# A change to a kernel

A Trainium2 kernel in raw Bass. Each change is traced through the code before it is run; then its result is given, and at the end why.

## The inputs

The reference program's inputs, by name, type and shape:

~~~text
x: float32 [3125, 256]
src: int32 [50000]
dst: int32 [50000]
edge_type_20: int32 [50000]
edge_type_8: int32 [50000]
edge_weight1: float32 [50000, 1]
node_type_4: int32 [3125]
L0_gnn_weight: float32 [20, 256, 256]
L1_gnn_W: float32 [256, 256]
L1_gnn_M: float32 [256, 256]
L2_gnn_k_linears: float32 [4, 256, 256]
L2_gnn_q_linears: float32 [4, 256, 256]
L2_gnn_v_linears: float32 [4, 256, 256]
L2_gnn_a_linears: float32 [4, 256, 256]
L2_gnn_relation_att: float32 [8, 4, 64, 64]
L2_gnn_relation_msg: float32 [8, 4, 64, 64]
L2_gnn_relation_pri: float32 [8, 4]
L2_gnn_skip: float32 [4]
L3_gnn_W: float32 [2, 256, 256]
L3_gnn_b: float32 [2, 256]
L3_gnn_resW: float32 [256, 256]
L3_gnn_resb: float32 [256]
~~~

## The kernel

This version passes the check below. Parts that the changes do not touch are left out, as marked.

~~~python
from contextlib import ExitStack
import concourse.bass as bass
from concourse import mybir
F32 = mybir.dt.float32
I32 = mybir.dt.int32
BF16 = mybir.dt.bfloat16
I16 = mybir.dt.int16
U16 = mybir.dt.uint16
ALU = mybir.AluOpType
ACT = mybir.ActivationFunctionType
AX = mybir.AxisListType
P = 128
NODES = 3125
EDGES = 50000
D = 256
# ... lines 16 to 22 left out
NT = -(-NODES // P)
# ... lines 24 to 31 left out
WINDOWS = NT + 1
# ... lines 33 to 49 left out
def sems(ctx, nc, stage, *names):
    return [ctx.enter_context(nc.semaphore(f"{stage}_{n}")) for n in names]
def bank(m, b, lo, hi):
    return m.ps[:, b, lo:hi]
def constants(nc, m):
    with ExitStack() as ctx:
        made, used = sems(ctx, nc, "const", "made", "used")
        m.spent = [made, used]
        block = ctx.enter_context(nc.Block())
        @block.gpsimd
        def _(pool):
            nc.gpsimd.iota(m.iota_i[:, :], [[1, P]], base=0, channel_multiplier=0).then_inc(made, 1)
            nc.gpsimd.iota(m.iota_p[:, :], [[1, 1]], base=0, channel_multiplier=1).then_inc(made, 1)
        @block.vector
        def _(dve):
            dve.wait_ge(made, 2)
            nc.vector.tensor_copy(m.cols[:, :], m.iota_i[:, :]).then_inc(used, 1)
            nc.vector.tensor_copy(m.rowid[:, :], m.iota_p[:, :]).then_inc(used, 1)
            nc.vector.memset(m.ones[:, :], 1.0).then_inc(used, 1)
            nc.vector.memset(m.eps[:, :], EPS).then_inc(used, 1)
            dve.wait_ge(used, 2)
            nc.vector.tensor_scalar(m.ident[:, :], m.cols[:, :], m.rowid[:, :], None, ALU.is_equal)
            nc.vector.tensor_scalar(m.lower[:, :], m.cols[:, :], m.rowid[:, :], None, ALU.is_gt)
class NodeSort:
    def __init__(self, ctx, nc, m, a):
# ... lines 75 to 84 left out
        (self.zeroed, self.types_in, self.counted, self.totals, self.grouped, self.spread) = sems(
            ctx, nc, "node", "zeroed", "types_in", "counted", "totals", "grouped", "spread")
        m.spent += [self.zeroed, self.types_in, self.counted, self.totals, self.grouped, self.spread]
# ... lines 88 to 139 left out
        first, after, held, base, skew, jump = (self.edge_f[:, k, :] for k in range(6))
# ... lines 141 to 172 left out
def sort_and_relation_table(nc, m, a):
    with ExitStack() as ctx:
# ... lines 175 to 201 left out
        (inputs, edges_in, x_in, x_zero, w_in, chain, counted, totals, weighed, placed, slots_ready,
         rec_zero, rec_ready, xs_ready, turned, xt_ready, product, emptied) = sems(
# ... lines 204 to 208 left out
        stored = sems(ctx, nc, "sort", "stored0", "stored1")
        m.spent += (inputs, edges_in, x_in, x_zero, w_in, chain, counted, totals, weighed, placed, slots_ready,
                      rec_zero, rec_ready, xs_ready, turned, xt_ready, product, emptied,
                      *stored)
        block = ctx.enter_context(nc.Block())
# ... lines 214 to 221 left out
        def _(sp):
            sp.dma_start(dst_i[:, :], a.dst).then_inc(edges_in, 16)
            sp.dma_start(src_i[:, :], a.src).then_inc(inputs, 16)
            sp.dma_start(r20_i[:, :], a.rel20).then_inc(inputs, 16)
            sp.dma_start(r8_i[:, :], a.rel8).then_inc(inputs, 16)
            sp.dma_start(weight[:, :], a.weight).then_inc(inputs, 16)
            nodes.sync(sp)
            sp.wait_ge(x_zero, 1)
            sp.dma_start(m.x[:, 0:NT - 1, :], a.x[0:(NT - 1) * P, :].rearrange("(t p) d -> p t d", p=P)).then_inc(x_in, 16)
            sp.dma_start(m.x[0:LAST, NT - 1, :], a.x[(NT - 1) * P:NODES, :]).then_inc(x_in, 16)
            for r in range(RELS20):
                sp.dma_start(w20[:, :, r * D:(r + 1) * D], a.w20[r].rearrange("(k p) d -> p k d", p=P)).then_inc(w_in, 16)
            def store(t, h):
                sp.dma_start(table[t * P:(t + 1) * P, h * half:(h + 1) * half], tb[:, h, :]).then_inc(stored[h], 16)
            for t in range(NT):
                for h in (0, 1):
                    sp.wait_ge(emptied, t * GROUPS20 + (h + 1) * HG)
                    store(t, h)
            sent = [sum(min(BURST, EJ - g * BURST) for g in range(b, -(-EJ // BURST), 2)) for b in (0, 1)]
            for h in (0, 1):
                sp.wait_ge(stored[h], 16 * NT)
                sp.wait_ge(scattered[h], 16 * sent[h])
        @block.gpsimd
        def _(pool):
            nc.gpsimd.memset(rec[:, :, :], 0.0).then_inc(rec_zero, 1)
            pool.wait_ge(rec_ready, 5)
            pool.wait_ge(slots_ready, 1)
            for j in range(EJ):
                b = j // BURST % 2
                if j % BURST == 0 and j >= 2 * BURST:
                    pool.wait_ge(scattered[b], 16 * bursts_before(j)[b])
                pool.indirect_dma_start(
                    out=m.records, out_offset=bass.IndirectOffsetOnAxis(ap=slots[:, j:j + 1], axis=0),
                    in_=rec[:, j, :], in_offset=None).then_inc(scattered[b], 16)
        @block.scalar
        def _(act):
# ... lines 258 to 267 left out
            def node_tile(t, first, last):
# ... lines 269 to 275 left out
                for g in range(GROUPS20):
                    if not first and g % HG == 0:
                        act.wait_ge(stored[g // HG], t * 16)
# ... lines 279 to 314 left out
        def _(dve):
# ... lines 316 to 362 left out
            W = WINDOWS
# ... lines 364 to 402 left out
def clear_spent(sp, m):
    for s in m.spent:
        sp.sem_clear(s)
    m.spent = []
def reload_records(nc, m):
    with ExitStack() as ctx:
        back, blank = sems(ctx, nc, "sorted", "records_back", "blank")
        block = ctx.enter_context(nc.Block())
        @block.sync
        def _(sp):
            clear_spent(sp, m)
            m.spent += [back, blank]
            sp.dma_start(m.rec[:, 0:USED, :], m.records.rearrange("(p t) f -> p t f", p=P)).then_inc(back, 16)
        @block.vector
        def _(dve):
            nc.vector.memset(m.rec[:, USED:TILES, :], 0.0).then_inc(blank, 1)
            dve.wait_ge(blank, 1)
            nc.vector.memset(m.rec[:, USED:TILES, F_DST], NO_DST).then_inc(blank, 1)
        @block.scalar
        def _(act):
            act.wait_ge(blank, 2)
            act.wait_ge(back, 16)
            for k, field in enumerate((F_ROW20, F_SRC)):
                nc.scalar.activation(m.rows_i[:, k, :], m.rec[:, :, field], ACT.Copy)
ROWS20, ROWS1, ROWS8 = range(3)
I_SLOT, I_NEED, I_WIN = range(3)
def edge_buffers(ctx, nc, m, stage):
    m.g = ctx.enter_context(nc.sbuf_tensor(f"{stage}_g", [P, 2 * RING, ACCW], F32))
    m.onehot = ctx.enter_context(nc.sbuf_tensor(f"{stage}_onehot", [P, 2 * UNROLL, P], F32))
    m.arrived, m.released = sems(ctx, nc, stage, "arrived", "released")
    m.spent += [m.arrived, m.released]
# ... lines 434 to 496 left out
class ItemColumns:
    PARTS = [(b, min(P, TILES - b * P)) for b in range(-(-TILES // P))]
    def __init__(self, ctx, nc, m):
# ... lines 500 to 502 left out
        self.turned, self.copied, self.placed, self.picks, self.found, self.lowered, self.ready = sems(
            ctx, nc, "columns", "turned", "copied", "placed", "picks", "found", "lowered", "ready")
        m.spent += [self.turned, self.copied, self.placed, self.picks, self.found, self.lowered, self.ready]
# ... lines 506 to 535 left out
    def vector(self, dve):
        m, nc = self.m, self.nc
        nc.vector.tensor_scalar(m.tile_key[:, :], m.rec[:, :, F_DST], float(P), m.rowid[:, :], ALU.mult, ALU.add)
        nc.vector.memset(m.dst_s[:, USED:TILES], NO_DST)
        dve.wait_ge(self.placed, 1)
        for b, n in self.PARTS:
            ins = nc.vector.tensor_scalar(m.pick[0:n, b, :], m.ps[0:n, 6, 0:2 * ITEMS], float(-b * P), m.rowid[0:n, :],
                                          ALU.add, ALU.is_equal)
        ins.then_inc(self.picks, 1)
        dve.wait_ge(self.found, 1)
        dve.wait_ge(self.lowered, 1)
        nc.vector.tensor_tensor(m.near[:, :], bank(m, 4, 0, 2 * ITEMS), m.low[:, :], ALU.subtract).then_inc(self.ready, 1)
        dve.wait_ge(self.ready, 2)
class TileSort:
    def __init__(self, ctx, nc, m, stage, first, count):
# ... lines 551 to 555 left out
        self.spread, self.ranked, self.permed, self.settled, self.kept = sems(
            ctx, nc, stage, "key_spread", "ranked", "permed", "settled", "settled_kept")
        m.spent += [self.spread, self.ranked, self.permed, self.settled, self.kept]
# ... lines 559 to 573 left out
    def vector(self, dve, i):
        m, nc = self.m, self.nc
        if i < self.count:
            t = self.first + i
            dve.wait_ge(self.spread, i + 1)
            if i >= 4:
                dve.wait_ge(self.permed, i - 3)
            if i >= 2:
                dve.wait_ge(self.ranked, i - 1)
            nc.vector.tensor_scalar(self.junk[:, i % 2, :], bank(m, self.SPREAD[i % 3], 0, P), m.tile_key[:, t:t + 1], 0.0,
                                    ALU.is_lt, ALU.add, accum_out=self.rank[:, i % 4:i % 4 + 1]).then_inc(self.ranked, 1)
        k = i - 1
        if 0 <= k < self.count:
            dve.wait_ge(self.ranked, k + 1)
            if k >= 4:
                dve.wait_ge(self.settled, k - 3)
            nc.vector.tensor_scalar(self.perm[:, k % 4, :], m.cols[:, :], self.rank[:, k % 4:k % 4 + 1], None,
                                    ALU.is_equal).then_inc(self.permed, 1)
# ... lines 592 to 598 left out
class SortedColumns:
    PART = 2 * ITEMS // 4
    TURN, FIND, MOVE, TURN_BACK, REPEAT = 180, 184, 187, 190, 190
    def __init__(self, ctx, nc, m, sorter):
# ... lines 603 to 606 left out
        self.turned, self.copied, self.found, self.moved, self.rows_turned, self.rows_copied, self.stored = sems(
            ctx, nc, "sorted_cols", "turned", "copied", "found", "moved", "rows_turned", "rows_copied", "stored")
        m.spent += [self.turned, self.copied, self.found, self.moved, self.rows_turned, self.rows_copied, self.stored]
# ... lines 610 to 628 left out
    def vector(self, dve, i):
        m, nc = self.m, self.nc
        if i == self.MOVE:
            dve.wait_ge(self.found, 1)
            nc.vector.tensor_tensor(m.near_s[:, :], bank(m, 5, 0, 2 * ITEMS), m.low[:, :], ALU.subtract).then_inc(self.moved, 1)
        if i == self.REPEAT:
            dve.wait_ge(self.moved, 1)
            nc.vector.tensor_copy(m.near_rep[:, :].rearrange("p (c h) -> p c h", h=HEADS),
                                  m.near_s[:, :].rearrange("p (c o) -> p c o", o=1).to_broadcast([P, 2 * ITEMS, HEADS]))
    def scalar(self, act):
# ... lines 639 to 650 left out
        for b in range(4):
            nc.scalar.dma_start(m.dst_rows[b * n * P:(b + 1) * n * P].rearrange("(t e) -> t e", e=P),
                                self.rows[0:n, b, :]).then_inc(self.stored, 16)
        act.wait_ge(self.stored, 64)
class SelfTerm:
    EVERY, AFTER, BANK = 6, 3, 3
    def __init__(self, ctx, nc, m, stage, weight, bias):
        self.nc, self.m, self.weight, self.bias = nc, m, weight, bias
        self.w = ctx.enter_context(nc.sbuf_tensor(f"{stage}_self_w", [P, 2, D], F32))
        self.weights_in, self.product, self.kept = sems(ctx, nc, stage, "self_weights_in", "self_product", "self_kept")
        m.spent += [self.weights_in, self.product, self.kept]
# ... lines 662 to 676 left out
    def vector(self, dve, i):
        t = self.tile(i - 1)
        if t is not None:
            m, nc = self.m, self.nc
            dve.wait_ge(self.product, t + 1)
            if self.bias is None:
                nc.vector.tensor_copy(m.q[:, t, :], bank(m, self.BANK, 0, D)).then_inc(self.kept, 1)
            else:
                nc.vector.tensor_tensor(m.q[:, t, :], self.bias, bank(m, self.BANK, 0, D), ALU.add).then_inc(self.kept, 1)
def aggregate_edges(nc, m, stage, table, rows, weighted=False, count=False, first=False, sorts=None, own=None, bias=None):
    BANKS = 3
    width = D + 1 if count else D
    with ExitStack() as ctx:
        edge_buffers(ctx, nc, m, stage)
        multiplied, onehot_ready, added, blank = sems(ctx, nc, stage, "multiplied", "onehot_ready", "added", "blank")
        m.spent += [multiplied, onehot_ready, added, blank]
        before = ItemColumns(ctx, nc, m) if first else None
# ... lines 694 to 696 left out
        block = ctx.enter_context(nc.Block())
        @block.gpsimd
        def _(pool):
            gather_all(pool, m, table, rows)
        @block.sync
        def _(sp):
            if self_term:
                self_term.load(sp)
            relay_pairs(sp, m, multiplied, UNROLL)
        @block.scalar
        def _(act):
            if before:
                before.scalar(act)
            if sorter:
                sorter.scalar(act)
            if columns:
                columns.scalar(act)
# ... lines 714 to 747 left out
        def _(dve):
            if before:
                before.vector(dve)
            if first:
                nc.vector.memset(m.acc[:, :, :], 0.0).then_inc(blank, 1)
# ... lines 753 to 770 left out
            def add(i):
                acc = window(m.acc, regs.win(i), 0, width)
                dve.wait_ge(multiplied, i + (UNROLL + 1))
                dve.wait_ge(added, i + UNROLL)
                nc.vector.tensor_tensor(acc, acc, bank(m, i % BANKS, 0, width), ALU.add).then_inc(added, 1)
# ... lines 776 to 788 left out
def attention_scores(nc, m):
# ... lines 790 to 792 left out
    with ExitStack() as ctx:
# ... lines 794 to 809 left out
        (spread_ready, q_spread, multiplied, scored, zeroed, near_turned, near_copied, stepped, gapped, score_turned,
         run_ready, top_ready, top_turned, topx_ready, apart_ready, onehot_ready, best_spread, absent_ready, best_ready,
         maxed) = sems(
# ... lines 813 to 815 left out
        loaded = sems(ctx, nc, "score", *(f"loaded{k}" for k in range(SPREADS // 2)))
        m.spent += [spread_ready, q_spread, multiplied, scored, zeroed, near_turned, near_copied, stepped, gapped,
                    score_turned, run_ready, top_ready, top_turned, topx_ready, apart_ready, onehot_ready, best_spread,
                    absent_ready, best_ready, maxed, *loaded]
        block = ctx.enter_context(nc.Block())
# ... lines 821 to 827 left out
        def _(sp):
            relay_pairs(sp, m, multiplied, UNROLL)
        @block.gpsimd
        def _(pool):
            gather_all(pool, m, m.table8k[0:ROWS * RELS8, :], ROWS8)
# ... lines 833 to 883 left out
        def _(act):
# ... lines 885 to 887 left out
            for i in range(total):
# ... lines 889 to 917 left out
                if 0 <= k < ITEMS:
                    s = k % UNROLL
                    act.wait_ge(apart_ready, k + 1)
                    nc.scalar.activation(m.onehot[:, 2 * s:2 * s + 2, :], apart[:, s, :, :], ACT.Relu, bias=m.ones[:, 0:1],
# ... lines 922 to 1014 left out
def attention_sum(nc, m):
    with ExitStack() as ctx:
# ... lines 1017 to 1023 left out
        (spread_ready, onehot_ready, max_spread, diff_ready, exp_ready, by_act, by_dve, multiplied, added) = sems(
            ctx, nc, "sum", "spread_ready", "onehot_ready", "max_spread", "diff_ready", "exp_ready",
            "by_act", "by_dve", "multiplied", "added")
        loaded = sems(ctx, nc, "sum", *(f"loaded{k}" for k in range(SPREADS // 2)))
        block = ctx.enter_context(nc.Block())
        ACT_HEADS = (2, 3)
        @block.sync
        def _(sp):
            relay_pairs(sp, m, multiplied, UNROLL)
        @block.gpsimd
        def _(pool):
            gather_all(pool, m, m.table8v[0:ROWS * RELS8, :], ROWS8)
# ... lines 1036 to 1085 left out
        def _(dve):
# ... lines 1087 to 1117 left out
            def add(i):
                acc = window(m.acc, regs.win(i))
                dve.wait_ge(multiplied, i + (UNROLL + 1))
                dve.wait_ge(added, i + UNROLL)
                nc.vector.tensor_tensor(acc, acc, bank(m, 4 + i % UNROLL, 0, ACCW), ALU.add).then_inc(added, 1)
# ... lines 1123 to 1133 left out
def layer_norm(nc, m, stage, prepare, out):
    with ExitStack() as ctx:
        chain, stats_ready, root_ready = sems(ctx, nc, stage, "norm_chain", "norm_stats", "norm_root")
        m.spent += [chain, stats_ready, root_ready]
        block = ctx.enter_context(nc.Block())
        @block.vector
        def _(dve):
            steps = [0]
            def step(ins):
                steps[0] += 1
                ins.then_inc(chain, 1)
                dve.wait_ge(chain, steps[0])
            prepare(step)
            for t in range(NT):
                step_or_none = nc.vector.bn_stats(m.stats[:, t, :], m.acc[:, t, 0:D])
            step(step_or_none)
            for t in range(NT):
                last = nc.vector.bn_aggr(m.mv[:, t, :], m.stats[:, t, :])
            last.then_inc(stats_ready, 1)
            dve.wait_ge(root_ready, 1)
            step(nc.vector.reciprocal(m.rstd[:, :], m.std[:, :]))
            for t in range(NT):
                nc.vector.tensor_scalar(out[:, t, 0:D], m.acc[:, t, 0:D], m.mv[:, t, 0:1], m.rstd[:, t:t + 1],
                                        ALU.subtract, ALU.mult)
        @block.scalar
        def _(act):
            act.wait_ge(stats_ready, 1)
            nc.scalar.activation(m.std[:, :], m.mv[:, :, 1], ACT.Sqrt, bias=m.eps[:, :], scale=1.0).then_inc(root_ready, 1)
class TileNorm:
    def __init__(self, ctx, nc, m, stage):
        self.nc, self.m = nc, m
        self.summed, self.stats_ready, self.merged, self.rooted, self.inverted, self.normed = sems(
            ctx, nc, stage, "norm_summed", "norm_stats", "norm_merged", "norm_rooted", "norm_inverted", "normed")
        m.spent += [self.summed, self.stats_ready, self.merged, self.rooted, self.inverted, self.normed]
    def gather_stats(self, dve, t):
        if 0 <= t < NT:
            dve.wait_ge(self.summed, t + 1)
            self.nc.vector.bn_stats(self.m.stats[:, t, :], self.m.acc[:, t, 0:D]).then_inc(self.stats_ready, 1)
# ... lines 1172 to 1175 left out
    def root(self, act, t):
        if 0 <= t < NT:
            act.wait_ge(self.merged, t + 1)
            self.nc.scalar.activation(self.m.std[:, t:t + 1], self.m.mv[:, t, 1:2], ACT.Sqrt, bias=self.m.eps[:, :],
                                      scale=1.0).then_inc(self.rooted, 1)
# ... lines 1181 to 1184 left out
    def norm(self, dve, t, out):
        if 0 <= t < NT:
            dve.wait_ge(self.inverted, t + 1)
            self.nc.vector.tensor_scalar(out[:, t, 0:D], self.m.acc[:, t, 0:D], self.m.mv[:, t, 0:1],
                                         self.m.rstd[:, t:t + 1], ALU.subtract, ALU.mult).then_inc(self.normed, 1)
    def vector(self, dve, i, out):
        self.norm(dve, i - 5, out)
        self.invert(dve, i - 4)
        self.merge(dve, i - 2)
        self.gather_stats(dve, i - 1)
class Projection:
    SLOTS = 4
    def __init__(self, ctx, nc, m, stage, weight, table, scale, turns, products):
# ... lines 1198 to 1202 left out
        self.weights_in, self.turned, self.xt_ready, self.product, self.tb_ready = sems(
            ctx, nc, stage, "weights_in", "turned", "xt_ready", "product", "tb_ready")
        self.stored = sems(ctx, nc, stage, *(f"stored{k}" for k in range(self.SLOTS)))
        m.spent += [self.weights_in, self.turned, self.xt_ready, self.product, self.tb_ready, *self.stored]
    def load(self, sp):
        sp.dma_start(self.w[:, :, :], self.weight.rearrange("(k p) d -> p k d", p=P)).then_inc(self.weights_in, 16)
    def store(self, sp, t):
        sp.wait_ge(self.tb_ready, t + 1)
        sp.dma_start(self.table[t * P:(t + 1) * P, :], self.tb[:, t % self.SLOTS, :]).then_inc(self.stored[t % self.SLOTS], 16)
    def stored_all(self, sp):
        for k in range(self.SLOTS):
            sp.wait_ge(self.stored[k], 16 * len(range(k, NT, self.SLOTS)))
# ... lines 1215 to 1218 left out
                pe.wait_ge(self.xt_ready, t - len(self.turns) + 1)
            for k in (0, 1):
                mm = pe.transpose(bank(self.m, self.turns[t % len(self.turns)], k * P, (k + 1) * P),
                                  src[:, t, k * P:(k + 1) * P], self.m.ident[:, :])
            mm.then_inc(self.turned, 1)
    def keep_turned(self, act, t):
        if 0 <= t < NT:
            act.wait_ge(self.turned, t + 1)
            self.nc.scalar.activation(self.m.xt[:, t, :, :], bank(self.m, self.turns[t % len(self.turns)], 0, D)
                                      .rearrange("p (k n) -> p k n", k=2), ACT.Copy).then_inc(self.xt_ready, 1)
    def multiply(self, pe, t):
        if 0 <= t < NT:
            if t == 0:
                pe.wait_ge(self.weights_in, 16)
            pe.wait_ge(self.xt_ready, t + 1)
            if t >= len(self.products):
                pe.wait_ge(self.tb_ready, t - len(self.products) + 1)
            for k in (0, 1):
                mm = pe.matmul(bank(self.m, self.products[t % len(self.products)], 0, D), self.m.xt[:, t, k, :],
                               self.w[:, k, :], start=(k == 0), stop=(k == 1))
            mm.then_inc(self.product, 1)
    def to_rows(self, act, t, kept=None):
        if 0 <= t < NT:
            if t >= self.SLOTS:
                act.wait_ge(self.stored[t % self.SLOTS], 16 * (t // self.SLOTS))
                if kept is not None:
                    act.wait_ge(kept, t - self.SLOTS + 1)
            act.wait_ge(self.product, t + 1)
            rows = bank(self.m, self.products[t % len(self.products)], 0, D)
            if self.scale is None:
                ins = self.nc.scalar.activation(self.tb[:, t % self.SLOTS, :], rows, ACT.Copy)
            else:
                ins = self.nc.scalar.activation(self.tb[:, t % self.SLOTS, :], rows, ACT.Copy, scale=self.scale[:, t:t + 1])
            ins.then_inc(self.tb_ready, 1)
def first_layer_nodes(nc, m, a):
    with ExitStack() as ctx:
        norm = TileNorm(ctx, nc, m, "rel")
        rows = Projection(ctx, nc, m, "conv", a.m1, m.table1, None, (0, 1, 2), (3, 4, 5))
        marks_back, = sems(ctx, nc, "marks", "marks_back")
        m.spent += [marks_back]
        block = ctx.enter_context(nc.Block())
# ... lines 1260 to 1265 stand in the diff
        @block.sync
        def _(sp):
            rows.load(sp)
            for t in range(NT):
                rows.store(sp, t)
            sp.wait_ge(m.marked, 16 * NT)
            with nc.allow_non_contiguous_dma(reason="two numbers per node"):
                sp.dma_start(m.marks[:, :, :], m.sorted_marks.rearrange("(t p) f -> p t f", p=P)).then_inc(marks_back, 16)
            rows.stored_all(sp)
            sp.wait_ge(marks_back, 16)
        @block.tensor
        def _(pe):
            for i in range(NT + 1):
                rows.turn(pe, i, m.x, norm.normed)
                rows.multiply(pe, i - 1)
        @block.scalar
        def _(act):
            for i in range(NT + 9):
                norm.root(act, i - 3)
                rows.keep_turned(act, i - 6)
# ... lines 1286 to 1296 stand in the diff
                                                   ALU.add).then_inc(norm.summed, 1)
            nc.vector.memset(m.acc[:, NT, :], 0.0)
def hidden_nodes(nc, m, a, h):
    with ExitStack() as ctx:
        rows = Projection(ctx, nc, m, "gcn1", a.w3[1], m.table1, m.dis, (0, 1, 2), (3, 4, 5))
        summed, cut, kept = sems(ctx, nc, "gcn1", "summed", "cut", "kept")
        m.spent += [summed, cut, kept]
        block = ctx.enter_context(nc.Block())
        @block.sync
        def _(sp):
            rows.load(sp)
            for t in range(NT):
                rows.store(sp, t)
            rows.stored_all(sp)
        @block.tensor
        def _(pe):
            for i in range(NT + 1):
                rows.turn(pe, i, h, cut)
                rows.multiply(pe, i - 1)
        @block.scalar
        def _(act):
            for i in range(NT + 2):
                rows.keep_turned(act, i)
                rows.to_rows(act, i - 2, kept)
        @block.vector
        def _(dve):
            for i in range(NT + 4):
                if i < NT:
                    nc.vector.scalar_tensor_tensor(h[:, i, :], m.acc[:, i, 0:D], m.dis[:, i:i + 1], m.q[:, i, :], ALU.mult,
                                                   ALU.add).then_inc(summed, 1)
                if 1 <= i <= NT:
                    dve.wait_ge(summed, i)
                    nc.vector.tensor_scalar(h[:, i - 1, :], h[:, i - 1, :], 0.0, None, ALU.max).then_inc(cut, 1)
                t = i - 4
                if 0 <= t < NT:
                    dve.wait_ge(rows.tb_ready, t + 1)
                    nc.vector.tensor_copy(m.acc[:, t, 0:D], rows.tb[:, t % rows.SLOTS, :]).then_inc(kept, 1)
# ... lines 1334 to 1341 stand in the diff
            for t in range(NT):
                n = min(P, NODES - t * P)
                sp.wait_ge(norm.normed, t + 1)
                sp.dma_start(out[t * P:t * P + n, :], h[0:n, t, :]).then_inc(stored, 16)
            sp.wait_ge(stored, 16 * NT)
# ... lines 1347 to 1361 stand in the diff
def attention_tables(nc, m, a):
    with ExitStack() as ctx:
        def sb(name, shape, dt=F32):
            return ctx.enter_context(nc.sbuf_tensor(name, shape, dt))
        w = sb("w_kvq", [P, 2, NTYPES, 3 * D])
        xs = sb("xs5", [P, NT, D])
        xc = sb("xc5", [P, 2, D])
        xt = sb("xt5", [P, 2, 2, P])
        kv = sb("kv5", [P, 2, 2 * D])
        kvt = sb("kvt5", [P, 2, 4, P])
        qs = sb("qs5", [P, 2, D])
        rel = sb("rel", [P, 2, 2, RELS8 * DK])
        att = sb("att", [DK, 2, RELS8, P])
        pri = sb("pri", [P, RELS8 * HEADS])
        tb = sb("tb5", [P, 2, RELS8, D])
        flat = sb("flat5", [NT, 2, P])
        into = sb("into5", [P, 4, GROUPS])
        into_i = sb("into_i", [P, GROUPS], I32)
        norm = TileNorm(ctx, nc, m, "conv")
        (weights_in, rel_in, chain, dis_summed, dis_rooted, joined, back0, back1, back2, back3, back4, marks_turned,
         marks_flat, marks_found, into_ready, rel_ready, picked, turned, xt_ready, typed, kv_ready, q_ready, kv_turned, kvt_ready,
         product, even, odd, att_turned, q_stored) = sems(
            ctx, nc, "att", "weights_in", "rel_in", "chain", "dis_summed", "dis_rooted", "joined", "back0", "back1",
            "back2", "back3", "back4", "marks_turned", "marks_flat", "marks_found", "into_ready", "rel_ready", "picked", "turned",
            "xt_ready", "typed", "kv_ready", "q_ready", "kv_turned", "kvt_ready", "product", "even", "odd", "att_turned",
            "q_stored")
        placed, stored, q_slots = m.placed, m.stored, m.q_slots
        back = [back0, back1, back2, back3, back4]
        m.spent += [weights_in, rel_in, chain, dis_summed, dis_rooted, joined, *back, marks_turned, marks_flat,
                    marks_found, into_ready, rel_ready, picked, turned, xt_ready, typed, kv_ready, q_ready, kv_turned, kvt_ready,
                    product, even, odd, att_turned, q_stored]
        block = ctx.enter_context(nc.Block())
        tables = [m.table8k.rearrange("(n r) d -> n (r d)", r=RELS8), m.table8v.rearrange("(n r) d -> n (r d)", r=RELS8)]
        PART = NT // 5
        G = GROUPS
        @block.sync
        def _(sp):
            for j, src in enumerate((a.k_lin, a.v_lin, a.q_lin)):
                for ty in range(NTYPES):
                    sp.dma_start(w[:, :, ty, j * D:(j + 1) * D], src[ty].rearrange("(k p) d -> p k d", p=P)).then_inc(weights_in, 16)
            for h in range(HEADS):
                o = (h % 2) * DK
                sp.dma_start(att[:, h // 2, :, o:o + DK], a.rel_att[:, h, :, :].rearrange("r d e -> d r e")).then_inc(rel_in, 16)
                sp.dma_start(rel[o:o + DK, 1, h // 2, :].rearrange("p (r e) -> p r e", r=RELS8),
                             a.rel_msg[:, h, :, :].rearrange("r d e -> d r e")).then_inc(rel_in, 16)
            sp.dma_start(pri[:, :], a.pri.rearrange("(o r) h -> o (r h)", o=1).to_broadcast([P, RELS8 * HEADS])).then_inc(rel_in, 16)
            for k, v in enumerate((a.b[0], a.b[1], a.resb)):
                sp.dma_start(m.bias[:, k, :], v.rearrange("(o n) -> o n", o=1).to_broadcast([P, D])).then_inc(m.bias_in, 16)
            sp.wait_ge(placed, 16 * NT)
            for part in range(5):
                sp.dma_start(xs[:, part * PART:(part + 1) * PART, :], m.sorted_x[part * PART * P:(part + 1) * PART * P, :]
                             .rearrange("(t p) d -> p t d", p=P)).then_inc(back[part], 16)
            for b in (0, 1):
                sp.wait_ge(q_slots[b], 16 * (G // 2))
            sp.dma_start(m.q[:, 0:NT, :], m.q_rows[0:ROWS, :].rearrange("(t p) d -> p t d", p=P)).then_inc(q_stored, 16)
            sp.wait_ge(q_stored, 16)
            for j in (0, 1):
                sp.wait_ge(stored[j], 16 * G)
            sp.wait_ge(m.bias_in, 48)
        @block.gpsimd
# ... lines 1422 to 1427 stand in the diff
            pool.wait_ge(into_ready, 1)
            for i in range(G):
                where = bass.IndirectOffsetOnAxis(ap=into_i[:, i:i + 1], axis=0)
                pool.wait_ge(q_ready, i + 1)
                pool.indirect_dma_start(out=m.q_rows, out_offset=where, in_=qs[:, i % 2, :],
                                        in_offset=None).then_inc(q_slots[i % 2], 16)
                for j in (0, 1):
                    pool.wait_ge(even, 4 * i + 2 * j + 2)
                    pool.wait_ge(odd, 4 * i + 2 * j + 2)
                    pool.indirect_dma_start(out=tables[j], out_offset=where,
                                            in_=tb[:, j, :, :].rearrange("p r d -> p (r d)"),
                                            in_offset=None).then_inc(stored[j], 16)
        @block.tensor
        def _(pe):
            for f in (0, 1):
                mm = pe.transpose(m.ps[0:NT, 0, f * P:(f + 1) * P], m.marks[:, :, f], m.ident[:, :])
            mm.then_inc(marks_turned, 1)
            pe.wait_ge(rel_in, 16 * 9)
            for hh in (0, 1):
                for r in range(RELS8):
                    mm = pe.transpose(bank(m, 4 + hh, r * DK, (r + 1) * DK), att[:, hh, r, :], m.ident[0:DK, 0:DK])
            mm.then_inc(att_turned, 1)
            pe.wait_ge(marks_flat, 1)
            for f in (0, 1):
                mm = pe.matmul(bank(m, 1, f * G, (f + 1) * G), flat[:, f, :], m.group_pick[0:NT, :], start=True, stop=True)
            mm.then_inc(marks_found, 1)
            regs = [pe.alloc_register(f"group_kind{k}") for k in range(3)]
            def load(i):
                pe.load([regs[i % 3]], m.groups[0:1, i, 1:2])
            def turn(i):
                pe.wait_ge(picked, i + 1)
                if i >= 1:
                    pe.wait_ge(xt_ready, i)
                for k in (0, 1):
                    mm = pe.transpose(bank(m, 0, k * P, (k + 1) * P), xc[:, i % 2, k * P:(k + 1) * P], m.ident[:, :])
                mm.then_inc(turned, 1)
            def by_type(i):
                kind = pe.snap(regs[i % 3], min_val=0, max_val=NTYPES - 1)
                pe.wait_ge(xt_ready, i + 1)
                if i >= 1:
                    pe.wait_ge(kv_ready, i)
                    pe.wait_ge(q_ready, i)
# ... lines 1470 to 1510 left out
        def to_table(eng, copy, i, half, done):
            for g in range(half, 8, 2):
                j, h = g // HEADS, g % HEADS
                if i >= 1:
                    eng.wait_ge(stored[j], i * 16)
# ... lines 1516 to 1518 left out
        def _(act):
# ... lines 1520 to 1522 left out
            act.wait_ge(marks_turned, 1)
            copy(flat[:, :, :], m.ps[0:NT, 0, 0:2 * P].rearrange("p (f n) -> p f n", f=2)).then_inc(marks_flat, 1)
            for t in range(NT):
                norm.root(act, t)
            regs = [act.alloc_register(f"group_tile{k}") for k in range(3)]
            def load(i):
                if i < G:
                    act.load([regs[i % 3]], m.groups[0:1, i, 0:1])
            def pick(i):
                if i < G:
                    if i >= 2:
                        act.wait_ge(turned, i - 1)
                    copy(xc[:, i % 2, :], window(xs, act.snap(regs[i % 3], min_val=0, max_val=NT - 1))).then_inc(picked, 1)
            for i in range(3):
                load(i)
            for b in range(5):
                act.wait_ge(back[b], 16)
            pick(0)
            pick(1)
            for i in range(G):
                pick(i + 2)
                load(i + 3)
                act.wait_ge(typed, i + 1)
                if i >= 2:
                    act.wait_ge(kv_turned, i - 1)
                copy(kv[:, i % 2, :], bank(m, 1, 0, 512)).then_inc(kv_ready, 1)
                act.wait_ge(kv_turned, i + 1)
                if i >= 2:
                    act.wait_ge(product, 8 * (i - 1))
                copy(kvt[:, i % 2, :, :], bank(m, 3, 0, 512).rearrange("p (c n) -> p c n", c=4)).then_inc(kvt_ready, 1)
                to_table(act, copy, i, 1, odd)
            for r in regs:
                act.free_register(r)
        @block.vector
        def _(dve):
            steps = [0]
            def step(ins):
                steps[0] += 1
                ins.then_inc(chain, 1)
                dve.wait_ge(chain, steps[0])
            nc.vector.tensor_scalar(m.dis[:, :], m.acc[:, 0:NT, D], 1.0, None, ALU.add).then_inc(dis_summed, 1)
# ... lines 1564 to 1573 stand in the diff
                                                   ALU.add).then_inc(norm.summed, 1)
                if i < NT:
                    nc.vector.tensor_tensor(m.acc[:, i, 0:D], m.acc[:, i, 0:D], m.q[:, i, :], ALU.add).then_inc(joined, 1)
            dve.wait_ge(norm.normed, NT)
            for t in range(NT - 1, WINDOWS):
                nc.vector.memset(m.acc[:, t, :], 0.0)
            nc.vector.memset(m.q[:, NT, :], 0.0)
            dve.wait_ge(dis_rooted, 1)
            nc.vector.reciprocal(m.dis[:, :], m.dis[:, :])
            dve.wait_ge(marks_found, 1)
            found = bank(m, 1, 0, 2 * G)
            step(nc.vector.tensor_scalar(into[:, 3, :], m.cols[:, 0:G], float(P), m.rowid[:, :], ALU.mult, ALU.add))
            step(nc.vector.scalar_tensor_tensor(into[:, 0, :], found[:, 0:G], -float(ROWS), into[:, 3, :], ALU.add, ALU.subtract))
            step(nc.vector.tensor_tensor(into[:, 1, :], found[:, G:2 * G], m.group_kind[:, :], ALU.is_equal))
            step(nc.vector.tensor_tensor(into[:, 2, :], into[:, 0, :], into[:, 1, :], ALU.mult))
            nc.vector.scalar_tensor_tensor(into_i[:, :], into[:, 2, :], float(ROWS), into[:, 3, :], ALU.add,
                                           ALU.add).then_inc(into_ready, 1)
            dve.wait_ge(rel_in, 16 * 9)
            step(nc.vector.tensor_scalar(pri[:, :], pri[:, :], 1.0 / SQRT_DK, None, ALU.mult))
            dve.wait_ge(att_turned, 1)
            for h in range(HEADS):
                o = (h % 2) * DK
                view = lambda v: v.rearrange("p (r e) -> p r e", r=RELS8)
                by = pri[o:o + DK, :].rearrange("p (r h) -> p r h", h=HEADS)[:, :, h:h + 1].to_broadcast([DK, RELS8, DK])
                ins = nc.vector.tensor_tensor(view(rel[o:o + DK, 0, h // 2, :]), by,
                                              view(m.ps[o:o + DK, 4 + h // 2, 0:512]), ALU.mult)
            ins.then_inc(rel_ready, 1)
            def columns(i):
                dve.wait_ge(turned, i + 1)
                if i >= 2:
                    dve.wait_ge(typed, i - 1)
                nc.vector.tensor_copy(xt[:, i % 2, :, :], bank(m, 0, 0, D).rearrange("p (k n) -> p k n", k=2)).then_inc(xt_ready, 1)
            columns(0)
            columns(1)
            for i in range(G):
                dve.wait_ge(typed, i + 1)
                if i >= 2:
                    dve.wait_ge(q_slots[i % 2], 16 * (i // 2))
                nc.vector.tensor_copy(qs[:, i % 2, :], bank(m, 2, 0, D)).then_inc(q_ready, 1)
                if i + 2 < G:
                    columns(i + 2)
                to_table(dve, nc.vector.tensor_copy, i, 0, even)
def attention_output(nc, m, a):
    with ExitStack() as ctx:
        def sb(name, shape, dt=F32):
            return ctx.enter_context(nc.sbuf_tensor(name, shape, dt))
        w = sb("w_a", [P, 2, NTYPES * D])
        xt = sb("xt8", [P, 2, 2, P])
        rden = sb("rden", [P, NT, HEADS])
# ... lines 1623 to 1627 left out
        weights_in, small_in, types_zero, chain, exp_ready, divided, turned, xt_ready, product, emptied, own, kept = sems(
            ctx, nc, "out", "weights_in", "small_in", "types_zero", "chain", "exp_ready", "divided", "turned", "xt_ready",
            "product", "emptied", "own", "kept")
        m.spent += [weights_in, small_in, types_zero, chain, exp_ready, divided, turned, xt_ready, product, emptied, own, kept]
        norm = TileNorm(ctx, nc, m, "att")
        rows = Projection(ctx, nc, m, "gcn0", a.w3[0], m.table1, m.dis, (6,), (7,))
        block = ctx.enter_context(nc.Block())
        @block.sync
        def _(sp):
            sp.dma_start(skip[:, :], a.skip.rearrange("(o n) -> o n", o=1).to_broadcast([P, NTYPES])).then_inc(small_in, 16)
            sp.wait_ge(types_zero, 1)
            with nc.allow_non_contiguous_dma(reason="a node per partition"):
                sp.dma_start(types_i[:, 0:NT - 1], a.node_type[0:(NT - 1) * P].rearrange("(t p) -> p t", p=P)).then_inc(small_in, 16)
                sp.dma_start(types_i[0:LAST, NT - 1:NT], a.node_type[(NT - 1) * P:NODES].rearrange("(p o) -> p o", o=1)).then_inc(small_in, 16)
            for ty in range(NTYPES):
                sp.dma_start(w[:, :, ty * D:(ty + 1) * D], a.a_lin[ty].rearrange("(k p) d -> p k d", p=P)).then_inc(weights_in, 16)
            rows.load(sp)
            for t in range(NT):
                rows.store(sp, t)
            rows.stored_all(sp)
        @block.tensor
        def _(pe):
            pe.wait_ge(weights_in, 16 * NTYPES)
            def turn(t):
# ... lines 1652 to 1654 left out
                for k in (0, 1):
                    mm = pe.transpose(bank(m, t % 2, k * P, (k + 1) * P), m.acc[:, t, k * P:(k + 1) * P], m.ident[:, :])
# ... lines 1657 to 1667 left out
            for i in range(NT + 4):
# ... lines 1669 to 1673 left out
                rows.turn(pe, i - 3, m.x, norm.normed)
        @block.scalar
        def _(act):
            act.wait_ge(small_in, 48)
            nc.scalar.activation(gate[:, :], skip[:, :], ACT.Exp, scale=-1.0).then_inc(exp_ready, 1)
            for i in range(NT + 6):
                if i < NT:
                    act.wait_ge(turned, i + 1)
                    if i >= 2:
                        act.wait_ge(product, i - 1)
                    nc.scalar.activation(xt[:, i % 2, :, :], bank(m, i % 2, 0, D).rearrange("p (k n) -> p k n", k=2),
                                         ACT.Copy).then_inc(xt_ready, 1)
                norm.root(act, i - 2)
                rows.keep_turned(act, i - 4)
                rows.to_rows(act, i - 5, kept)
        @block.vector
        def _(dve):
# ... lines 1691 to 1696 left out
            step(nc.vector.tensor_scalar(rden[:, :, :], m.acc[:, 0:NT, D:ACCW], 1e-30, None, ALU.max))
            step(nc.vector.reciprocal(rden[:, :, :], rden[:, :, :]))
            def divide(t):
                v = m.acc[:, t, 0:D].rearrange("p (h d) -> p h d", d=DK)
                nc.vector.tensor_tensor(v, v, rden[:, t, :].rearrange("p (h o) -> p h o", o=1).to_broadcast([P, HEADS, DK]),
                                        ALU.mult).then_inc(divided, 1)
            def combine(t):
                dve.wait_ge(product, t + 1)
                for ty in range(NTYPES):
                    prev = m.x[:, t, :] if ty == 0 else tmp[:, t % 2, ty - 1, :]
                    into = m.acc[:, t, 0:D] if ty == NTYPES - 1 else tmp[:, t % 2, ty, :]
# ... lines 1708 to 1714 left out
                ins.then_inc(norm.summed, 1)
                dve.wait_ge(norm.summed, t + 1)
# ... lines 1717 to 1725 left out
            for i in range(NT + 6):
                if i + 4 < NT:
                    divide(i + 4)
                if i < NT:
                    combine(i)
                    norm.gather_stats(dve, i)
                    norm.merge(dve, i)
                norm.invert(dve, i - 1)
                norm.norm(dve, i - 1, m.x)
                t = i - 5
                if 0 <= t < NT:
                    dve.wait_ge(rows.tb_ready, t + 1)
                    nc.vector.tensor_copy(m.acc[:, t, 0:D], rows.tb[:, t % rows.SLOTS, :]).then_inc(kept, 1)
def vector_block(nc, m, stage, body):
    with ExitStack() as ctx:
        chain, = sems(ctx, nc, stage, "chain")
        m.spent.append(chain)
        block = ctx.enter_context(nc.Block())
        @block.vector
        def _(dve):
            steps = [0]
            def step(ins):
                steps[0] += 1
                ins.then_inc(chain, 1)
                dve.wait_ge(chain, steps[0])
            body(step)
def four_graph_layers(nc, a, out):
    with ExitStack() as ctx:
# ... lines 1754 to 1787 left out
        m.sp_tick, = sems(ctx, nc, "own", "sp_tick")
        m.scattered = sems(ctx, nc, "all", "scattered0", "scattered1")
        m.marked, m.placed = sems(ctx, nc, "all", "marked", "placed")
        m.stored = sems(ctx, nc, "all", "stored_k", "stored_v")
        m.q_slots = sems(ctx, nc, "all", "q_slot0", "q_slot1")
        constants(nc, m)
        with ExitStack() as c2:
            made, = sems(c2, nc, "ids", "made")
            m.spent.append(made)
# ... lines 1797 to 1799 left out
            def _(pool):
                nc.gpsimd.iota(ids_i[:, :], [[1, ITEMS]], base=0, channel_multiplier=0).then_inc(made, 1)
            @block.vector
            def _(dve):
                dve.wait_ge(made, 1)
                nc.vector.tensor_copy(m.cols16[:, :], m.iota_i[:, :])
                nc.vector.tensor_copy(m.item_ids[:, :], ids_i[:, :])
# ... lines 1807 to 1809 left out
        m.acc = sb("acc", [P, WINDOWS, ACCW])
# ... lines 1811 to 1815 left out
        m.q = sb("q", [P, WINDOWS, D])
        m.mx = sb("mx", [P, WINDOWS, HEADS])
        m.bias = sb("bias", [P, 3, D])
        m.gathered = sems(ctx, nc, "all", *(f"gathered{k}" for k in range(RING)))
        m.gather_stages = 0
        m.mx_written, m.bias_in = sems(ctx, nc, "all", "mx_written", "bias_in")
# ... lines 1822 to 1825 left out
        feat = m.acc[:, 0:NT, 0:D]
# ... lines 1827 to 1843 left out
            def _(sp):
                clear_spent(sp, m)
# ... lines 1846 to 1851 left out
            def _(sp):
                clear_spent(sp, m)
# ... lines 1854 to 1865 left out
            def _(sp):
                clear_spent(sp, m)
# ... lines 1868 to 1896 left out
~~~

## The check

Each version is built for the chip and then run in the instruction-level simulator with its race detector on. The run must end, and the outputs must be finite and agree with the reference within bounds. A version can fail by a data race, a semaphore race, a deadlock, NaN or inf, wrong values, a read of memory that it has not written, or a refusal by the build. The simulator fills memory that was never written with NaN and refuses most reads of bytes that still belong to an earlier tile.

## Change 1, to the kernel above

~~~diff
--- before.py
+++ after.py
@@ -1260,6 +1260,8 @@
         @block.gpsimd
         def _(pool):
             for t in range(NT):
+                pool.wait_ge(norm.normed, t + 1)
+                nc.gpsimd.memset(m.acc[:, t, :], 0.0)
                 pool.indirect_dma_start(
                     out=m.sorted_marks, out_offset=bass.IndirectOffsetOnAxis(ap=m.node_pos[:, t:t + 1], axis=0),
                     in_=m.node_mark[:, t, :], in_offset=None).then_inc(m.marked, 16)
@@ -1286,11 +1288,7 @@
                 rows.to_rows(act, i - 8)
         @block.vector
         def _(dve):
-            for i in range(NT + 6):
-                t = i - 6
-                if 0 <= t < NT:
-                    dve.wait_ge(norm.normed, t + 1)
-                    nc.vector.memset(m.acc[:, t, :], 0.0)
+            for i in range(NT + 5):
                 norm.vector(dve, i, m.x)
                 if i < NT:
                     nc.vector.scalar_tensor_tensor(m.acc[:, i, 0:D], m.acc[:, i, 0:D], 0.0, m.x[:, i, :], ALU.max,
@@ -1334,8 +1332,8 @@
 def last_nodes(nc, m, h, out):
     with ExitStack() as ctx:
         norm = TileNorm(ctx, nc, m, "gcn")
-        joined, stored = sems(ctx, nc, "end", "joined", "stored")
-        m.spent += [joined, stored]
+        joined, cut, stored = sems(ctx, nc, "end", "joined", "cut", "stored")
+        m.spent += [joined, cut, stored]
         block = ctx.enter_context(nc.Block())
         @block.sync
         def _(sp):
@@ -1347,15 +1345,20 @@
         @block.scalar
         def _(act):
             for t in range(NT):
+                act.wait_ge(joined, t + 1)
+                nc.scalar.activation(h[:, t, :], m.acc[:, t, 0:D], ACT.Relu).then_inc(cut, 1)
+                norm.root(act, t - 4)
+            for t in range(NT - 4, NT):
                 norm.root(act, t)
+        @block.gpsimd
+        def _(pool):
+            for t in range(NT):
+                pool.wait_ge(cut, t + 1)
+                nc.gpsimd.tensor_tensor(m.acc[:, t, 0:D], h[:, t, :], m.x[:, t, :], ALU.add).then_inc(norm.summed, 1)
         @block.vector
         def _(dve):
-            for i in range(NT + 7):
-                norm.vector(dve, i - 1, h)
-                if 1 <= i <= NT:
-                    dve.wait_ge(joined, i)
-                    nc.vector.scalar_tensor_tensor(m.acc[:, i - 1, 0:D], m.acc[:, i - 1, 0:D], 0.0, m.x[:, i - 1, :], ALU.max,
-                                                   ALU.add).then_inc(norm.summed, 1)
+            for i in range(NT + 9):
+                norm.vector(dve, i - 3, h)
                 if i < NT:
                     nc.vector.scalar_tensor_tensor(m.acc[:, i, 0:D], m.acc[:, i, 0:D], m.dis[:, i:i + 1], m.q[:, i, :],
                                                    ALU.mult, ALU.add).then_inc(joined, 1)
@@ -1422,6 +1425,7 @@
         def _(pool):
             for t in range(NT):
                 pool.wait_ge(norm.normed, t + 1)
+                nc.gpsimd.memset(m.acc[:, t, :], 0.0)
                 pool.indirect_dma_start(
                     out=m.sorted_x, out_offset=bass.IndirectOffsetOnAxis(ap=m.node_pos[:, t:t + 1], axis=0),
                     in_=m.x[:, t, :], in_offset=None).then_inc(placed, 16)
@@ -1564,10 +1568,6 @@
             dve.wait_ge(dis_summed, 1)
             for i in range(NT + 7):
                 norm.vector(dve, i - 1, m.x)
-                t = i - 8
-                if 0 <= t < NT:
-                    dve.wait_ge(norm.normed, t + 1)
-                    nc.vector.memset(m.acc[:, t, :], 0.0)
                 if 1 <= i <= NT:
                     dve.wait_ge(joined, i)
                     nc.vector.scalar_tensor_tensor(m.acc[:, i - 1, 0:D], m.acc[:, i - 1, 0:D], 0.0, m.x[:, i - 1, :], ALU.max,
~~~

### Trace

1. Hunks in order, with NT = 25 (3125 nodes over 128 rows) and `WINDOWS = NT + 1` = 26, so acc windows are 0..25.
 - `first_layer_nodes`, gpsimd: a wait on `norm.normed` and a memset of `m.acc[:, t, :]` are added before each marks scatter.
 - `first_layer_nodes`, vector: the loop shrinks from NT+6 to NT+5; the DVE wait on `normed` and the DVE memset of `acc[:, t]` are removed.
 - `last_nodes`, semaphores: `cut` is added and put in `m.spent`.
 - `last_nodes`, scalar: Relu of `m.acc[:, t, 0:D]` into `h[:, t, :]`, `cut` +1, `norm.root` delayed by 4, with a tail for the last four.
 - `last_nodes`, gpsimd: a new body adds `h` and `m.x` into `m.acc`, `norm.summed` +1.
 - `last_nodes`, vector: the fused max/add is removed, the loop runs NT+9 trips, and norm runs at i-3.
 - `attention_tables`, gpsimd: a memset of `m.acc[:, t, :]` is added after the existing `normed` wait.
 - `attention_tables`, vector: the memset at t = i-8 is removed with its wait.

2. `first_layer_nodes` loop length. `norm.vector(dve, i, m.x)` calls `self.norm(dve, i - 5, out)`. Trip 0 gives -5 (nothing), trip 5 gives window 0, trip 12 gives window 7, the last trip i = 29 gives window 24. All 25 windows are normalised, so `normed` reaches 25 and the pool's last `pool.wait_ge(norm.normed, t + 1)` is satisfied.

3. `first_layer_nodes` memory: can the pool clear `acc[:, t]` while DVE still uses it? The last use is the `tensor_scalar` in `norm`, which reads `m.acc[:, t, 0:D]` and carries `.then_inc(self.normed, 1)`. Before it, `dve.wait_ge(self.inverted, t + 1)` sits behind root and merge, and the `bn_stats` read carries `stats_ready`. The body of `merge` is left out, so its wait on `stats_ready` is not printed. The trailing DVE line there is `nc.vector.memset(m.acc[:, NT, :], 0.0)`, window 25, while the pool covers 0..24. These are disjoint windows, so the two engines do not meet.

4. `first_layer_nodes` waits: does delaying the scatter form a cycle? SP waits `m.marked` at 16 * NT only after its stores. Those need ScalarE, TensorE and `normed`, none of which waits on the pool. DVE does not wait on the pool either. The removed DVE wait served only the removed memset.

5. `last_nodes` schedule. On DVE trip i: norm(i-8), invert(i-7), merge(i-5), gather_stats(i-4), then the joined write of window i.
 - Trips 0 to 3 write windows 0..3 and nothing else. Trip 4 waits `summed` >= 1, met by pool trip 0 after ScalarE `cut` 1 after `joined` 1.
 - ScalarE trip 4 does Relu 4, then root(0), needing `merged` 1, which DVE issues at trip 5. DVE trip 5 needs nothing from ScalarE past what trip 0 gave.
 - DVE trip 7 inverts window 0, needing that root; ScalarE trip 4 needs `joined` 5, issued on trip 4.
 - Middle trip 15: invert(8) needs root(8), done on ScalarE trip 12, which needs `joined` 13 and `merged` 9 (DVE trip 13). Both precede it.
 - End: ScalarE's main loop roots up to 20, and the tail does 21..24. DVE trip i = 33 is the last, norm(25)? The range is NT+9 = 34, so i = 33 gives norm(25), outside `t < NT`; i = 32 gives norm(24).

6. Correction to step 5: the count is one trip longer than needed and harmless. `self.norm(dve, i - 5, out)` is called with i-3, so norm(i-8) reaches 24 at i = 32, and trip 33 is empty because of the guards. No wait is left unmet.

7. `last_nodes` data. Does the pool's write overlap another access? It writes `m.acc[:, t, 0:D]` after `cut` t+1, and that Relu, the earlier reader, increments on completion. `gather_stats` waits `summed` t+1. `norm` rewrites `h[:, t]` after a chain that includes `summed`, so the pool's read of `h` is complete. Operands are SBUF fp32 by all printed use, and the Trainium skill denies GpSimd only PSUM here. The binding of `h` at the call is left out. A separate buffer or a view of acc both keep the arithmetic max(acc, 0) + x. A binding to `m.x` would break it, but nothing printed shows that.

8. `attention_tables`, windows 0..23. The pool memset follows `pool.wait_ge(norm.normed, t + 1)`. DVE's accesses to window t are the `joined` and `summed` writes, `bn_stats` and `norm`, all upstream of that count. The degree column read, `m.acc[:, 0:NT, D]`, completes before the loop through `dve.wait_ge(dis_summed, 1)`. These windows are ordered.

9. `attention_tables`, the last windows. The removed DVE memset used t = i-8 over range(NT+7), so i topped out at 31 and t at 23. Window 24 was therefore left to the tail, which the diff does not touch:
 `dve.wait_ge(norm.normed, NT)`
 `for t in range(NT - 1, WINDOWS):`
 `nc.vector.memset(m.acc[:, t, :], 0.0)`
 That clears windows 24 and 25. The new pool loop is `for t in range(NT)`, so its final trip t = 24 runs `nc.gpsimd.memset(m.acc[:, t, :], 0.0)` on window 24 as well.

10. Is there an order between those two writes of `acc[:, 24, :]`? The pool's is released by `normed` >= 25, and DVE's by the same `normed` >= 25. The pool memset has no `then_inc`, and DVE's next waits are `dis_rooted` and `marks_found`, from ScalarE and TensorE, after the memset anyway. DVE's tail memsets carry no increment, and the pool's wait precedes its own memset with nothing between. The Trainium skill's architecture page says the engines run in parallel and synchronise only through semaphores. The two engines therefore write the same bytes of window 24 with no order, on every schedule. Both store zero, so the final bytes would match, but the accesses stay an unordered write pair.

11. Remaining check in that block: does the pool's later work hang? `into_ready` and `q_ready` come from DVE, which does not wait on the pool's memsets, and the scatter of `m.x[:, t, :]` keeps its wait. No cycle appears.

12. Weighing. The `last_nodes` rewrite and the `first_layer_nodes` move are consistent as printed; the unseen binding of `h` is only a possibility. The certain fault is in `attention_tables`, which by the data it uses comes before `last_nodes`: window NT-1 is cleared by GpSimd and by DVE, both released by the same semaphore value. The forecast is that the race detector reports a write-write conflict on `m.acc[:, 24, :]`.

Verdict before the run: it fails with a data race (chance of passing: 4 in 100).

### Result

The version failed with a data race.

~~~text
RaceCondition: Single-core race (core 0)
WRITE(acc) without proper synchronization with prior op WRITE(acc) which is DVE instruction #2759, but this WRITE is only synchronized with DVE instructions through #2758.
Prior Instruction I-33318 : DVE Memset wait:S[conv_normed]>=25 out=[dt.float32@acc_set+6240:[[6760, 128], [1, 260]]] mode=Const constant=0 
Current Instruction I-30050 :  PL Memset wait:S[conv_normed]>=25 out=[dt.float32@acc_set+6240:[[6760, 128], [1, 260]]] mode=Const constant=0 
~~~

## Trying a fix

Steps 9 and 10 found it: offset 6240 is 24 * 260, window 24. I-33318 is the DVE tail memset, I-30050 the new pool memset, both released by `conv_normed` >= 25. One writer must remain; starting the tail at `NT` leaves the pool windows 0..24 and DVE window 25.

~~~diff
--- before.py
+++ after.py
@@ -1576,5 +1576,5 @@
                     nc.vector.tensor_tensor(m.acc[:, i, 0:D], m.acc[:, i, 0:D], m.q[:, i, :], ALU.add).then_inc(joined, 1)
             dve.wait_ge(norm.normed, NT)
-            for t in range(NT - 1, WINDOWS):
+            for t in range(NT, WINDOWS):
                 nc.vector.memset(m.acc[:, t, :], 0.0)
             nc.vector.memset(m.q[:, NT, :], 0.0)
~~~

With `WINDOWS` = 26 the DVE tail clears only window 25 and the pool clears 0..24, so every window is zeroed once and no byte has two writers. No semaphore count changes. The remaining risk is `last_nodes`, which the first run likely never reached: its new ScalarE and pool steps rest on the unprinted binding of `h`. Their waits trace cleanly, so passing is likely. Chance of passing: 90 in 100.

The patched version passed the check.

The run confirms that the overlap on window 24 was the fault the check met and that `last_nodes`, with its unprinted binding of `h`, passes too; the patched version was not run on a chip. The patch cures it, adds no order and gives up no part of the change. "One writer must remain" is too strong: a semaphore between the two memsets would also order them. The guess that `last_nodes` was "likely never reached" rests on left-out call lines.

## Why change 1 failed

The deciding rule is the message's: a write must be synchronised with another engine's prior write of the same bytes. The Trainium skill's architecture page agrees that engines synchronise only through semaphores, and a wait that releases both engines orders neither against the other.

In the passing kernel the t = i - 8 loop stopped at 23, so the tail alone cleared window 24, on DVE's own queue. Both memsets store 0.0, so on a chip this pair would likely leave the right data; not run.

The trace in hindsight. The forecast before the first run was right, and for the reported cause.

Step 5 is false where it says "DVE trip 5 needs nothing from ScalarE past what trip 0 gave": trip 5 runs `gather_stats` for window 1, which waits `summed` >= 2, hence `cut` 2 from ScalarE trip 1. No cycle follows, since that trip waits only on `joined` 2.

Step 11's "which does not wait on the pool's memsets" holds only for direct waits. DVE's `columns(0)`, ahead of every `q_ready`, waits `turned`, which follows `picked`, `back` and SP's `sp.wait_ge(placed, 16 * NT)`, so it follows the pool's scatters, each issued after a memset. No cycle follows, since that pool loop waits only on `normed`.

Step 12's order of `attention_tables` before `last_nodes` rests on left-out call lines. Step 7's doubt about the binding of `h`, and the unprinted `merge` in step 3, are settled by the patched version as far as the simulator checks.

To carry over. When clears move from one engine to another, list the index range of every remaining clear of that buffer, tails included. An index covered on both engines behind one shared wait value, with no other order between the two clears, is an unordered write pair even if both store the same constant.
